# A change to a kernel

A Trainium2 kernel in raw Bass. Each change is traced through the code before it is run; then its result is given, and at the end why.

## The inputs

From the reference program:

~~~python
kernel_name = 'mk_gnn_preln_d4_gnn_r32_810f37'
~~~

The reference program's inputs, by name, type and shape:

~~~text
x: float32 [3125, 16]
src: int32 [103125]
dst: int32 [103125]
edge_attr_16: float32 [103125, 16]
L0_gnn_W1: float32 [16, 64]
L0_gnn_b1: float32 [64]
L0_gnn_W2: float32 [64, 64]
L0_gnn_b2: float32 [64]
L0_gnn_W3: float32 [64, 16]
L0_gnn_b3: float32 [16]
L1_gnn_pre_w1: float32 [16, 256]
L1_gnn_pre_b1: float32 [256]
L1_gnn_pre_w2: float32 [256, 256]
L1_gnn_pre_b2: float32 [256]
L1_gnn_conv_w: float32 [256, 256]
L1_gnn_conv_b: float32 [256]
L1_gnn_post_w1: float32 [512, 256]
L1_gnn_post_b1: float32 [256]
L1_gnn_post_w2: float32 [256, 16]
L1_gnn_post_b2: float32 [16]
L3_gnn_W_msg: float32 [16, 256]
L3_gnn_b_msg: float32 [256]
L3_gnn_W_attn: float32 [16, 256]
L3_gnn_b_attn: float32 [256]
~~~

## The kernel

This version passes the check below. Parts that the changes do not touch are left out, as marked.

~~~python
from contextlib import ExitStack
import concourse.bass as bass
from concourse import mybir
F32 = mybir.dt.float32
BF16 = mybir.dt.bfloat16
I32 = mybir.dt.int32
ALU = mybir.AluOpType
ACT = mybir.ActivationFunctionType
X = mybir.AxisListType.X
P = 128
NODES = 3125
EDGES = 103125
F = 16
TILES = -(-NODES // P)
NPAD = TILES * P
EPAD = -(-EDGES // P) * P
HID0 = 64
HID1 = 256
LN_EPS = 1e-5
W = 16
STRIPS = -(-(NODES + 1) // W)
COLS = STRIPS * W
GROUP = 2 * P
GROUPS = EPAD // GROUP
PAIRS = GROUPS + STRIPS - 1
RUNS = 2
HOTS = 5
BODY = 8 * HOTS
# ... lines 29 to 31 left out
PAIR_TILES = -(-TURNS * BODY // P)
QW = TILES * W
HALFQ = QW // 2
BANKS = 8
CHUNKS = 7
CW = COLS // CHUNKS
SLOTS = 4
GSTEPS = -(-(EPAD + (SLOTS - 1) * (NODES + 1)) // (SLOTS * P))
GTOTAL = GSTEPS * P
BG = 5
BLK = BG * SLOTS
BLOCKS = GSTEPS // BG
TURN = 4
TURNS_IN_CHUNK = 4
CH = F * F
ROW = 3 * CH
KE = 2 * F
# ... lines 49 to 57 stand in the diff
    def __init__(self, eng, sem):
        self.eng, self.sem, self.n = eng, sem, 0
    def add(self, ins):
        ins.then_inc(self.sem, 1)
        self.n += 1
    def then(self, ins):
        self.add(ins)
        self.wait_all()
    def wait_all(self):
        self.eng.wait_ge(self.sem, self.n)
def bc(ap, axis, n):
    shape = list(ap.shape)
    shape.insert(axis, n)
    return ap.unsqueeze(axis).broadcast_to(shape)
def program(nc, io, out):
    with ExitStack() as ctx:
        def sem(name):
            return ctx.enter_context(nc.semaphore(name))
        def dram(name, shape, dt):
            return nc.dram_tensor(name, shape, dt, kind="Internal").ap()
        keep = {
            "last_row": ctx.enter_context(nc.sbuf_tensor("last_row", [P, TILES], I32)),
            "x": ctx.enter_context(nc.sbuf_tensor("x_sb", [P, TILES, F], F32)),
            "ident": ctx.enter_context(nc.sbuf_tensor("ident", [P, P], F32)),
            "ones": ctx.enter_context(nc.sbuf_tensor("ones", [P, P], F32)),
# ... lines 83 to 97 left out
        with ExitStack() as graph:
            keep["edges"] = graph.enter_context(nc.sbuf_tensor("edges", [P, TILES, COLS + W], BF16))
            keep["deg"] = graph.enter_context(nc.sbuf_tensor("deg", [P, 3, TILES], F32))
            keep["indeg"] = graph.enter_context(nc.sbuf_tensor("indeg", [P, TILES], F32))
            keep["missing"] = graph.enter_context(nc.sbuf_tensor("missing", [P, GORDER, SLOTS], BF16))
            build_edges(nc, io, keep, d, sem)
            degrees(nc, io, keep, d, sem)
            with nc.sbuf_tensor("start", [P, GORDER], I32) as keep["start"]:
                with ExitStack() as fetching:
                    fetch = Fetch(nc, fetching, io, keep, d, sem)
# ... lines 108 to 114 stand in the diff
def build_edges(nc, io, keep, d, sem):
    ident, ones, edges = keep["ident"], keep["ones"], keep["edges"]
    with ExitStack() as ctx:
        def sb(name, shape, dt=F32):
            return ctx.enter_context(nc.sbuf_tensor(name, shape, dt))
# ... lines 120 to 128 left out
        with ExitStack() as prep:
            def tb(name, shape, dt=F32):
                return prep.enter_context(nc.sbuf_tensor(name, shape, dt))
# ... lines 132 to 153 left out
            tr = prep.enter_context(nc.psum_tensor("tr", [P, PAIR_TILES, 4, P], F32))
# ... lines 155 to 263 left out
        acc = ctx.enter_context(nc.psum_tensor("acc", [P, BANKS, 512], F32))
# ... lines 265 to 314 left out
def degrees(nc, io, keep, d, sem):
    ident, ones, edges, deg, indeg = (keep[n] for n in ("ident", "ones", "edges", "deg", "indeg"))
    with ExitStack() as ctx:
        def sb(name, shape, dt=F32):
            return ctx.enter_context(nc.sbuf_tensor(name, shape, dt))
# ... lines 320 to 323 left out
        turned = ctx.enter_context(nc.psum_tensor("turned", [P, TILES], F32))
        g_ready, g_sum, g_row, g_turn, g_raw, g_sqrt, g_dve, g_x = (
            sem(n) for n in ("g_ready", "g_sum", "g_row", "g_turn", "g_raw", "g_sqrt", "g_dve", "g_x"))
        with nc.Block() as block:
            @block.sync
            def _(sp):
                sp.dma_start(keep["x"][:, :, :], io["x"].rearrange("(t p) f -> p t f", p=P)).then_inc(g_x, 16)
                sp.wait_ge(g_x, 16)
            @block.tensor
            def _(pe):
                pe.wait_ge(g_ready, 1)
                times_edges(pe, nc, sums, [lambda k: ones_b[:, :]], edges, g_sum)
                pe.wait_ge(g_row, CHUNKS + 1)
                for t in range(TILES):
                    ins = nc.tensor.matmul(turned[:, t:t + 1], colsum[0:1, t * P:(t + 1) * P], ones[0:1, 0:1],
                                           start=True, stop=True)
                ins.then_inc(g_turn, 1)
            @block.vector
            def _(dve):
# ... lines 343 to 354 left out
                v.add(nc.vector.reciprocal(deg[:, 0, :], raw[:, 0, :]))
                v.then(nc.vector.reciprocal(deg[:, 2, :], raw[:, 1, :]))
            @block.scalar
            def _(act):
                act.wait_ge(g_raw, 1)
# ... lines 360 to 394 stand in the diff
        def sb(name, shape, dt=F32):
            return ctx.enter_context(nc.sbuf_tensor(name, shape, dt))
        upto, before = sb("upto", [P, P]), sb("before", [P, P])
        laneI, lane = sb("q_laneI", [P, 256], I32), sb("q_lane", [P, 256], BF16)
        numberI, number = sb("numberI", [P, GSTEPS], I32), sb("number", [P, GSTEPS])
# ... lines 400 to 403 left out
        total, cum, gend = sb("q_total", [P, TILES]), sb("q_cum", [P, TILES]), sb("gend", [P, TILES])
        hi, hiI, lo, off = (sb("q_hi", [P, TILES]), sb("q_hiI", [P, TILES], I32), sb("q_lo", [P, TILES]),
# ... lines 406 to 411 left out
        small = ctx.enter_context(nc.psum_tensor("q_small", [P, 2, TILES], F32))
# ... lines 413 to 513 left out
def layer_norm(dve, v, x, h, mean, cen, need_sqrt, sqrt_done, count):
# ... lines 515 to 518 left out
    v.then(dve.tensor_reduce(mean[:, :], h[:, :, :], X, ALU.add))
    dve.tensor_scalar(mean[:, :], mean[:, :], 1.0 / F, LN_EPS, ALU.mult, ALU.add).then_inc(need_sqrt, 1)
    dve.wait_ge(sqrt_done, count)
    v.then(dve.reciprocal(mean[:, :], mean[:, :]))
    v.then(dve.tensor_tensor(h[:, :, :], cen[:, :, :], bc(mean[:, :], 2, F), ALU.mult))
    v.then(dve.tensor_scalar(h[:, :, :], h[:, :, :], 0.0, None, ALU.max))
def split3(dve, v, value, rest, parts):
# ... lines 526 to 532 stand in the diff
        for g, lhs in enumerate(groups):
            for k in range(TILES):
                ins = nc.tensor.matmul(out[:, bass.ds(n, 1), 0:CW], lhs(k), edges[:, k, bass.ds(n * CW, CW)],
# ... lines 536 to 682 stand in the diff
                v.then(nc.vector.tensor_tensor(x[:, :, :], x[:, :, :], h, ALU.add))
def layer1_nodes(nc, io, keep, d, sem, fetch):
    ident, edges, x = keep["ident"], keep["edges"], keep["x"]
    PART = 5
# ... lines 687 to 692 stand in the diff
        h, cen, mean = sb("h1", [P, TILES, F]), sb("cen1", [P, TILES, F]), sb("mean1", [P, TILES])
        w1, w2, wc = sb("pre_w1", [F, HID1]), sb("pre_w2", [P, 2, HID1]), sb("conv_w", [P, 2, HID1])
        b1, b2, bconv = sb("pre_b1", [P, 2]), sb("pre_b2", [P, 2]), sb("conv_b", [P, HID1])
        hT, a1T, h2T = sb("hT", [F, PN]), sb("a1T", [P, 2, PN]), sb("h2T_part", [P, 2, PN])
        m, rest = sb("m", [P, PART, HID1]), sb("m_rest", [P, PART, HID1])
# ... lines 698 to 705 stand in the diff
                sp.dma_start(w1[:, :], io["L1_gnn_pre_w1"]).then_inc(n_w, 16)
                sp.dma_start(w2[:, :, :], io["L1_gnn_pre_w2"].rearrange("(k p) n -> p k n", p=P)).then_inc(n_w, 16)
                sp.dma_start(wc[:, :, :], io["L1_gnn_conv_w"].rearrange("(k p) n -> p k n", p=P)).then_inc(n_w, 16)
                sp.dma_start(b1[:, :], io["L1_gnn_pre_b1"]).then_inc(n_w, 16)
                sp.dma_start(b2[:, :], io["L1_gnn_pre_b2"]).then_inc(n_w, 16)
                sp.dma_start(bconv[:, :], io["L1_gnn_conv_b"].rearrange("(a n) -> a n", a=1).broadcast_to([P, HID1])
                             ).then_inc(n_w, 16)
                for c in range(ROUNDS):
                    sp.wait_ge(n_h2T, 2 * (c + 1))
                    sp.dma_start(d["h2T"][:, :, c * PN:(c + 1) * PN].rearrange("k p n -> p k n"), h2T[:, :, :]
                                 ).then_inc(n_dh, 16)
                    sp.wait_ge(n_split, c + 1)
# ... lines 718 to 733 stand in the diff
                pe.wait_ge(n_h, 1)
                for c in range(ROUNDS):
                    if c:
                        pe.wait_ge(n_h2T, 2 * c)
                    for t in range(PART):
                        ins = nc.tensor.transpose(high[0:F, t // 4, (t % 4) * P:(t % 4 + 1) * P],
                                                  h[:, c * PART + t, :], ident[:, :])
# ... lines 741 to 790 left out
            def _(dve):
# ... lines 792 to 799 left out
                for c in range(ROUNDS):
# ... lines 801 to 807 left out
                    nc.vector.tensor_scalar(m[:, :, :], m[:, :, :], 0.0, None, ALU.max).then_inc(n_read, 1)
                    dve.wait_ge(n_read, c + 1)
                    if c:
                        dve.wait_ge(n_dm, 32 * c)
                    v.then(nc.vector.tensor_copy(parts[:, :, 0, :], m[:, :, :]))
                    v.then(nc.vector.tensor_tensor(rest[:, :, :], m[:, :, :], parts[:, :, 0, :], ALU.subtract))
# ... lines 814 to 820 stand in the diff
    with ExitStack() as ctx:
        def sb(name, shape, dt=F32):
            return ctx.enter_context(nc.sbuf_tensor(name, shape, dt))
        parts = sb("msg_parts", [P, 2, TILES, 3, P], BF16)
        stage = sb("agg_stage", [P, CW])
        got = [sb(f"got_order{v}", [P, TURN, SLOTS, KE]) for v in range(2)]
        efT = [sb(f"efT{v}", [SLOTS * KE, TURN, P]) for v in range(2)]
        rowsum, raw = keep["indeg"], deg[:, 1, :]
        acc = ctx.enter_context(nc.psum_tensor("acc1", [P, CHUNKS, 512], F32))
        tr = ctx.enter_context(nc.psum_tensor("tr1", [SLOTS * KE, TURN, P], F32))
        m_load = [sem("m_load0"), sem("m_load1")]
        m_store, m_sum, m_evac, m_dve, m_raw, m_sqrt = (sem("m_" + n) for n in "store sum evac dve raw sqrt".split())
# ... lines 833 to 838 stand in the diff
                do(n + f * CHUNKS)
        def gathered(eng, j, r):
            eng.wait_ge(u_load[r % 2], (j * 2 + (r // 2 + 1)) * 16)
# ... lines 842 to 849 stand in the diff
                load(0, 0)
                load(1, 1)
                def chunk(f, j):
                    for r in range(TURNS_IN_CHUNK):
                        turn = j * TURNS_IN_CHUNK + r
                        sp.wait_ge(y_evac, turn + 1)
                        if r < TURNS_IN_CHUNK - 2 or not isinstance(j, int) or j < 2 * CHUNKS - 1:
                            sp.wait_ge(y_copied, turn + 1)
                            load(turn + 2, r % 2)
                        groups = bass.ds(j * (TURNS_IN_CHUNK * TURN) + r * TURN, TURN)
                        sp.dma_start(d["ef_order"][:, groups, :], efT[r % 2][:, :, :]).then_inc(u_stored[r % 2], 16)
# ... lines 861 to 867 stand in the diff
                    chunk(1, n + CHUNKS)
                chunk(1, 2 * CHUNKS - 1)
# ... lines 870 to 875 stand in the diff
                    if f:
                        pe.wait_ge(m_evac, j - f * CHUNKS + 1)
# ... lines 878 to 890 stand in the diff
                                        tr[:, g, :], got[r % 2][:, g, :, :].rearrange("p c k -> p (c k)"), ident[:, :])
                                turned.then_inc(y_turned, 1)
                                r += 1
# ... lines 894 to 900 stand in the diff
                    later = not isinstance(j, int) or j > 0
                    for r in range(TURNS_IN_CHUNK):
                        act.wait_ge(y_turned, j * TURNS_IN_CHUNK + (r + 1))
                        if r >= 2 or later:
                            act.wait_ge(u_stored[r % 2], (j * 2 + r // 2) * 16)
                        nc.scalar.copy(efT[r % 2][:, :, :], tr[:, :, :]).then_inc(y_evac, 1)
# ... lines 907 to 917 left out
            def _(dve):
                def chunk(j):
                    for r in range(TURNS_IN_CHUNK):
# ... lines 921 to 928 left out
                        turn = j * TURNS_IN_CHUNK + r
# ... lines 930 to 944 left out
    ident, x = keep["ident"], keep["x"]
    with ExitStack() as ctx:
        def sb(name, shape, dt=F32):
            return ctx.enter_context(nc.sbuf_tensor(name, shape, dt))
        w1, w2 = sb("post_w1", [P, 4, HID1]), sb("post_w2", [P, 2, F])
        b1, b2 = sb("post_b1", [P, 2]), sb("post_b2", [F, 1])
# ... lines 951 to 1015 left out
            def _(dve):
                nc.vector.memset(oT[:, COLS:NPAD], 0.0).then_inc(p_tail, 1)
                dve.wait_ge(p_x, 1)
                v = Line(dve, p_dve)
                v.then(nc.vector.tensor_tensor(x[:, :, :], x[:, :, :],
                                               xps[:, :].rearrange("p (t f) -> p t f", f=F), ALU.add))
def layer2(nc, io, keep, d, sem):
    ident, ones, edges, deg, x = (keep[n] for n in ("ident", "ones", "edges", "deg", "x"))
    with ExitStack() as ctx:
        def sb(name, shape, dt=F32):
            return ctx.enter_context(nc.sbuf_tensor(name, shape, dt))
        parts = sb("parts2", [P, TILES, P], BF16)
        h, cen, mean = sb("h_2", [P, TILES, F]), sb("cen2", [P, TILES, F]), sb("mean2", [P, TILES])
        agg = sb("agg2", [3 * F, NPAD])
        sel = sb("sel2", [3 * F, F])
        blank = sb("blank", [1, 2 * CH])
        acc = ctx.enter_context(nc.psum_tensor("acc2", [P, CHUNKS, 512], F32))
        small = ctx.enter_context(nc.psum_tensor("small2", [P, TILES * F], F32))
        r_sel, r_dve, r_sq, r_sqd, r_parts, r_agg, r_evac, r_small, r_h, r_st, r_blank = (
            sem("r_" + s) for s in "sel dve sq sqd parts agg evac small h st blank".split())
        with nc.Block() as block:
# ... lines 1037 to 1047 left out
            def _(pool):
                nc.gpsimd.memset(blank[:, :], 0.0).then_inc(r_blank, 1)
                pool.wait_ge(r_blank, 1)
                nc.gpsimd.memset(blank[:, 0:2 * CH].rearrange("p (i a o) -> p i a o", a=2, o=F)[:, :, 0, :], 1.0
                                 ).then_inc(r_blank, 1)
# ... lines 1053 to 1063 left out
            def _(act):
                for n in range(2):
                    act.wait_ge(r_sq, n + 1)
                    nc.scalar.activation(mean[:, :], mean[:, :], ACT.Sqrt).then_inc(r_sqd, 1)
                    if n == 0:
                        for c in range(CHUNKS):
                            act.wait_ge(r_agg, c + 1)
                            nc.scalar.copy(agg[:, c * CW:(c + 1) * CW], acc[0:3 * F, c, 0:CW]).then_inc(r_evac, 1)
            @block.vector
            def _(dve):
                v = Line(dve, r_dve)
                v.add(nc.vector.memset(parts[:, :, :], 0.0))
# ... lines 1076 to 1082 stand in the diff
                                               bc(deg[:, 2, :], 2, F), ALU.mult))
                v.then(nc.vector.tensor_tensor(x[:, :, :], x[:, :, :], h[:, :, :], ALU.add))
                layer_norm(dve, v, x, h, mean, cen, r_sq, r_sqd, 2)
                nc.vector.tensor_copy(cen[:, :, :], h[:, :, :]).then_inc(r_h, 1)
class Steps:
    def __init__(self, eng, sem):
        self.eng, self.sem, self.n = eng, sem, 0
    def add(self, ins):
        ins.then_inc(self.sem, 1)
        self.n += 1
        return self.n
    def wait(self, n):
        self.eng.wait_ge(self.sem, n)
    def then(self, ins):
        self.wait(self.add(ins))
# ... lines 1098 to 1101 left out
def attention(nc, io, keep, d, sem, out):
    ident, ones, x = keep["ident"], keep["ones"], keep["x"]
    with ExitStack() as ctx:
        def sb(name, shape, dt=F32, c=ctx):
            return c.enter_context(nc.sbuf_tensor(name, shape, dt))
# ... lines 1107 to 1116 left out
        def sb(name, shape, dt=F32):
            return ctx.enter_context(nc.sbuf_tensor(name, shape, dt))
# ... lines 1119 to 1123 left out
        before, this, after = (ids[:, n, :] for n in range(3))
        with nc.Block() as block:
            @block.sync
            def _(sp):
                for n in range(3):
                    sp.dma_start(ids[:, n, :], d["node_wide"][n:n + GTOTAL].rearrange("(p j) -> p j", p=P)
                                 ).then_inc(k_load, 16)
                sp.wait_ge(k_load, 48)
            @block.gpsimd
            def _(pool):
                nc.gpsimd.iota(headI[:, :], [[1, 1]], base=-1, channel_multiplier=GSTEPS).then_inc(k_head, 1)
# ... lines 1135 to 1160 left out
    src, ident = keep["src"], keep["ident"]
# ... lines 1162 to 1173 left out
        def sb(name, shape, dt=F32):
            return ctx.enter_context(nc.sbuf_tensor(name, shape, dt))
# ... lines 1176 to 1185 left out
        pairs = sb("pairs", [P, BG, 2 * F, F])
# ... lines 1187 to 1247 left out
                def gather(u, b, copies):
                    pool.wait_ge(a_gix[u], copies)
                    pool.sem_inc(a_go, 1)
                    for s in range(BLK):
                        nc.gpsimd.indirect_dma_start(
                            out=hs[u][:, s, :], out_offset=None, in_=d["h_table"],
                            in_offset=bass.IndirectOffsetOnAxis(ap=gix[u][:, s:s + 1], axis=0)).then_inc(a_gather[u], 16)
# ... lines 1255 to 1289 left out
                    def add(g):
                        if before is not None:
                            summed(u, before, g)
# ... lines 1293 to 1526 left out
    ident, ones = keep["ident"], keep["ones"]
    with ExitStack() as ctx:
        def sb(name, shape, dt=F32):
            return ctx.enter_context(nc.sbuf_tensor(name, shape, dt))
# ... lines 1531 to 1534 left out
        cols = sb("cols", [P, 12, P])
        sh = sb("sh", [P, 2, P])
        tmp = sb("mtmp", [P, 2, 4, P])
        acc = sb("macc", [P, 2, 2, P])
# ... lines 1539 to 1574 left out
            def _(act):
                for n in range(2):
                    act.wait_ge(j_in, n + 1)
                    nc.scalar.activation(tmp[:, :, 2 * n:2 * n + 2, :], tmp[:, :, 2 * n:2 * n + 2, :], ACT.Exp
                                         ).then_inc(j_exp, 1)
# ... lines 1580 to 1634 left out
    ROUNDS = TILES // PART
    full = NODES // P
    with ExitStack() as ctx:
        def sb(name, shape, dt=F32):
            return ctx.enter_context(nc.sbuf_tensor(name, shape, dt))
# ... lines 1640 to 1652 left out
            def _(sp):
                sp.wait_ge(z_dve, ROUNDS)
                sp.dma_start(out[0:full * P, :].rearrange("(t p) f -> p t f", p=P), x[:, 0:full, :]).then_inc(z_out, 16)
                sp.dma_start(out[full * P:NODES, :], x[0:NODES - full * P, full, :]).then_inc(z_out, 16)
                sp.wait_ge(z_out, 32)
# ... lines 1658 to 1718 left out
    io = {k[3:]: nc.dram_tensor(k, v.shape, mb.dt.from_np(v.dtype), kind="ExternalInput").ap()
          for k, v in arrays.items()}
# ... lines 1721 to 1723 left out
~~~

## The check

Each version is built for the chip and then run in the instruction-level simulator with its race detector on. The run must end, and the outputs must be finite and agree with the reference within bounds. A version can fail by a data race, a semaphore race, a deadlock, NaN or inf, wrong values, a read of memory that it has not written, or a refusal by the build. The simulator fills memory that was never written with NaN and refuses most reads of bytes that still belong to an earlier tile.

## Change 1, to the kernel above

~~~diff
--- before.py
+++ after.py
@@ -49,9 +49,15 @@
 SPARE = NPAD - 1
 GORDER = 2 * CHUNKS * TURNS_IN_CHUNK * TURN
 BIG = 1e30
-FETCH0 = GORDER // TURN // 2 - 5
+TURNS_ALL = GORDER // TURN
+FETCH0, FETCH1 = 23, 38
+FRONT = (CHUNKS + 1) // 2
+BACK = CHUNKS - FRONT
+FRONT_TILES = FRONT * CW // P
 FAR = 1 << 20
 assert EPAD % GROUP == 0 and COLS % CHUNKS == 0 and GSTEPS % BG == 0 and BLOCKS % 2 == 0
+assert FRONT_TILES * P == FRONT * CW and BACK * CW < (TILES - FRONT_TILES) * P <= FRONT * CW
+assert (TURNS_ALL - FETCH1) * TURN % (W // 2) == 0 and (TURNS_ALL - FETCH1) * TURN <= TILES * W // 2
 assert GORDER >= GSTEPS and GSTEPS <= 256 and (2 * CHUNKS) * (COLS // (2 * CHUNKS)) == COLS
 assert PAIR_TILES * P >= TURNS * BODY and QW <= 512 and 2 * HALFQ <= 512
 class Line:
@@ -108,7 +114,7 @@
                     edge_groups(nc, io, keep, d, sem)
                     layer0(nc, io, keep, d, sem, fetch)
                     layer1_nodes(nc, io, keep, d, sem, fetch)
-            layer1_sum(nc, io, keep, d, sem)
+            layer1_sum(nc, io, keep, d, sem, fetch)
             layer1_post(nc, io, keep, d, sem)
             layer2(nc, io, keep, d, sem)
         attention(nc, io, keep, d, sem, out)
@@ -360,35 +366,30 @@
                 nc.scalar.activation(raw[:, :, :], raw[:, :, :], ACT.Sqrt).then_inc(g_sqrt, 1)
                 act.wait_ge(g_sqrt, 1)
 class Fetch:
-    PAIRS = GORDER // TURN // 2
+    ROOMS = 3
     def __init__(self, nc, ctx, io, keep, d, sem):
         self.nc, self.edge_rows, self.start, self.edges_order = nc, io["edge_rows"], keep["start"], d["edges_order"]
-        self.ix = [ctx.enter_context(nc.sbuf_tensor(f"ix{v}", [P, TURN], I32)) for v in range(2)]
-        self.got = [ctx.enter_context(nc.sbuf_tensor(f"got{v}", [P, TURN, SLOTS * KE], F32)) for v in range(2)]
-        self.gathered = [sem("y_gather0"), sem("y_gather1")]
-        self.stored = [sem("y_stored0"), sem("y_stored1")]
-        self.y_idx, self.y_go = sem("y_idx"), sem("y_go")
-    def gather(self, pool, i, v):
-        nc = self.nc
-        nc.gpsimd.tensor_copy(self.ix[v][:, :], self.start[:, bass.ds(i * (2 * TURN) + v * TURN, TURN)]
-                              ).then_inc(self.y_idx, 1)
-        pool.wait_ge(self.y_idx, i * 2 + (v + 1))
-        pool.sem_inc(self.y_go, 1)
+        self.got = [ctx.enter_context(nc.sbuf_tensor(f"got{v}", [P, TURN, SLOTS * KE], F32)) for v in range(self.ROOMS)]
+        self.gathered = [sem(f"y_gather{v}") for v in range(self.ROOMS)]
+        self.stored = [sem(f"y_stored{v}") for v in range(self.ROOMS)]
+    def index(self, g):
+        return self.start[:, g:g + 1]
+    def gather(self, pool, turn, index, got):
+        v, n = turn % self.ROOMS, turn // self.ROOMS
+        if n:
+            pool.wait_ge(self.stored[v], 16 * n)
         for g in range(TURN):
-            nc.gpsimd.indirect_dma_start(
-                out=self.got[v][:, g, :], out_offset=None, in_=self.edge_rows,
-                in_offset=bass.IndirectOffsetOnAxis(ap=self.ix[v][:, g:g + 1], axis=0)).then_inc(self.gathered[v], 16)
-    def gather_again(self, pool, i, v):
-        pool.wait_ge(self.gathered[v], i * (16 * TURN))
-        pool.wait_ge(self.stored[v], i * 16)
-        self.gather(pool, i, v)
-    def store(self, sp, i, v):
-        sp.wait_ge(self.gathered[v], i * (16 * TURN) + 16 * TURN)
-        sp.dma_start(self.edges_order[bass.ds(i * (2 * P) + v * P, P), :],
-                     self.got[v][:, :, :].rearrange("p g n -> p (g n)")).then_inc(self.stored[v], 16)
-    def wait_stored(self, sp, pairs):
-        for v in range(2):
-            sp.wait_ge(self.stored[v], 16 * pairs)
+            self.nc.gpsimd.indirect_dma_start(
+                out=got[v][:, g, :], out_offset=None, in_=self.edge_rows,
+                in_offset=bass.IndirectOffsetOnAxis(ap=index(turn * TURN + g), axis=0)).then_inc(self.gathered[v], 16)
+    def store(self, eng, turn, got):
+        v, n = turn % self.ROOMS, turn // self.ROOMS
+        eng.wait_ge(self.gathered[v], 16 * TURN * (n + 1))
+        eng.dma_start(self.edges_order[turn * P:(turn + 1) * P, :],
+                      got[v][:, :, :].rearrange("p g n -> p (g n)")).then_inc(self.stored[v], 16)
+    def wait_stored(self, sp, turns):
+        for v in range(self.ROOMS):
+            sp.wait_ge(self.stored[v], 16 * len(range(v, turns, self.ROOMS)))
 def edge_groups(nc, io, keep, d, sem):
     ones, indeg, start, missing = keep["ones"], keep["indeg"], keep["start"], keep["missing"]
     with ExitStack() as ctx:
@@ -526,7 +527,7 @@
     v.then(dve.tensor_copy(parts[0], value))
     v.then(dve.tensor_tensor(rest, value, parts[0], ALU.subtract))
     v.then(dve.tensor_copy(parts[1], rest))
-    v.then(dve.tensor_tensor(parts[2], rest, parts[1], ALU.subtract))
+    return dve.tensor_tensor(parts[2], rest, parts[1], ALU.subtract)
 def times_edges(pe, nc, out, groups, edges, done):
     last = len(groups) - 1
     with pe.Fori(0, CHUNKS) as n:
@@ -536,147 +537,200 @@
                                        start=(g == 0 and k == 0), stop=(g == last and k == TILES - 1))
         ins.then_inc(done, 1)
 def layer0(nc, io, keep, d, sem, fetch):
-    ident, ones, edges, deg, x = (keep[n] for n in ("ident", "ones", "edges", "deg", "x"))
+    ident, edges, deg, x = (keep[n] for n in ("ident", "edges", "deg", "x"))
     dis = deg[:, 0, :]
     with ExitStack() as ctx:
         def sb(name, shape, dt=F32):
             return ctx.enter_context(nc.sbuf_tensor(name, shape, dt))
-        parts = sb("parts", [P, TILES, 2 * P], BF16)
+        parts = sb("parts", [P, TILES, 3 * HID0], BF16)
         y = sb("y", [P, TILES, HID0])
         rest = sb("rest", [P, TILES, HID0])
-        mean = sb("mean", [P, TILES])
+        mean, dis2, root = sb("mean", [P, TILES]), sb("dis2", [P, TILES]), sb("root", [P, TILES])
         agg = sb("agg", [P, NPAD])
-        w1, w2, w3 = sb("w1", [3 * F, HID0]), sb("w2", [2 * HID0, HID0]), sb("w3", [HID0, F])
-        sel = sb("sel", [3 * F, F])
-        b1, b2, b3 = sb("b1", [P, HID0]), sb("b2", [P, HID0]), sb("b3", [P, F])
+        w1, w2, w3 = sb("w1", [HID0 + 3 * F, HID0]), sb("w2", [2 * HID0, HID0]), sb("w3", [HID0, F])
+        sel = sb("sel", [HID0 + 3 * F, F])
+        b1, b2, b3 = sb("b1", [P, HID0]), sb("b2", [TILES, HID0]), sb("b3", [P, F])
+        rootT = sb("rootT", [TILES, P])
         h = rest[:, :, 0:F]
         cen = rest[:, :, F:2 * F]
-        h2T = sb("h2T_sb", [HID0, 4 * P])
+        bias2 = y[0:TILES, :, :]
         acc = ctx.enter_context(nc.psum_tensor("acc0", [P, CHUNKS, 512], F32))
         small = ctx.enter_context(nc.psum_tensor("small0", [P, 512], F32))
-        (c_w, c_dve, c_sq, c_sqd, c_parts, c_agg, c_evac, c_small, c_used) = (
-            sem(n) for n in ("c_w", "c_dve", "c_sq", "c_sqd", "c_parts", "c_agg", "c_evac", "c_small", "c_used"))
-        G1 = [range(t, min(t + 8, TILES)) for t in range(0, TILES, 8)]
-        G3 = [range(t, min(t + 4, TILES)) for t in range(0, TILES, 4)]
+        (c_w, c_dve, c_sq, c_sqd, c_root, c_turned, c_rootT, c_parts, c_agg, c_evac, c_small, c_used, c_bias, c_z,
+         c_relu) = (sem("c_" + n) for n in "w dve sq sqd root turned rootT parts agg evac small used bias z relu".split())
+        GROUP_TILES = [range(t, min(t + 7, TILES)) for t in range(0, TILES, 7)]
+        NG = len(GROUP_TILES)
+        LOADS = 18
+        PASS1, PASS2 = FRONT, FRONT + CHUNKS
+        def cw(n):
+            return slice(n * CW, (n + 1) * CW)
+        def node_cols(t):
+            low, at = (0, t) if t < FRONT_TILES else (HID0, t - FRONT_TILES)
+            return slice(low, low + 3 * F), slice(at * P, (at + 1) * P)
         with nc.Block() as block:
             @block.sync
             def _(sp):
-                for a in range(3):
-                    sp.dma_start(w1[a * F:(a + 1) * F, :], io["L0_gnn_W1"]).then_inc(c_w, 16)
-                    sp.dma_start(sel[a * F:(a + 1) * F, :], ident[0:F, 0:F]).then_inc(c_w, 16)
+                for low in (0, HID0):
+                    for a in range(3):
+                        at = slice(low + a * F, low + (a + 1) * F)
+                        sp.dma_start(w1[at, :], io["L0_gnn_W1"]).then_inc(c_w, 16)
+                        sp.dma_start(sel[at, :], ident[0:F, 0:F]).then_inc(c_w, 16)
                 for a in range(2):
                     sp.dma_start(w2[a * HID0:(a + 1) * HID0, :], io["L0_gnn_W2"]).then_inc(c_w, 16)
                 sp.dma_start(w3[:, :], io["L0_gnn_W3"]).then_inc(c_w, 16)
                 for b, name in ((b1, "L0_gnn_b1"), (b2, "L0_gnn_b2"), (b3, "L0_gnn_b3")):
                     sp.dma_start(b[:, :], io[name].rearrange("(a n) -> a n", a=1).broadcast_to(list(b.shape))
                                  ).then_inc(c_w, 16)
-                with sp.Fori(0, FETCH0) as i:
-                    for v in range(2):
-                        fetch.store(sp, i, v)
-                sp.wait_ge(c_w, 16 * 12)
-                fetch.wait_stored(sp, FETCH0)
+                for turn in range(FETCH0):
+                    fetch.store(sp, turn, fetch.got)
+                sp.wait_ge(c_w, 16 * LOADS)
             @block.gpsimd
             def _(pool):
-                for v in range(2):
-                    fetch.gather(pool, 0, v)
-                with pool.Fori(1, FETCH0) as i:
-                    for v in range(2):
-                        fetch.gather_again(pool, i, v)
+                for turn in range(FETCH0):
+                    fetch.gather(pool, turn, fetch.index, fetch.got)
             @block.scalar
             def _(act):
+                def evacuate(count, rows, n):
+                    act.wait_ge(c_agg, count)
+                    nc.scalar.activation(agg[0:rows, cw(n)], acc[0:rows, n, 0:CW], ACT.Copy).then_inc(c_evac, 1)
                 act.wait_ge(c_sq, 1)
                 nc.scalar.activation(mean[:, :], mean[:, :], ACT.Sqrt).then_inc(c_sqd, 1)
-                for rnd, rows in ((0, 3 * F), (1, P), (2, 3 * F)):
-                    for n in range(CHUNKS):
-                        act.wait_ge(c_agg, rnd * CHUNKS + n + 1)
-                        nc.scalar.activation(agg[0:rows, n * CW:(n + 1) * CW], acc[0:rows, n, 0:CW],
-                                             ACT.Copy).then_inc(c_evac, 1)
-                act.wait_ge(c_evac, 3 * CHUNKS)
+                for n in range(FRONT):
+                    evacuate(n + 1, P if n < BACK else HID0, n)
+                for n in range(CHUNKS + 1):
+                    if n < CHUNKS:
+                        evacuate(PASS1 + n + 1, P, n)
+                    if n:
+                        act.wait_ge(c_z, n)
+                        nc.scalar.activation(agg[0:HID0, cw(n - 1)], acc[0:HID0, n - 1, 0:CW], ACT.Relu
+                                             ).then_inc(c_relu, 1)
+                for n in range(FRONT):
+                    evacuate(PASS2 + n + 1, P if n < BACK else HID0, n)
+                act.wait_ge(c_evac, PASS2 + FRONT)
             @block.tensor
             def _(pe):
-                lo = lambda k: parts[:, k, 0:P]
-                hi = lambda k: parts[:, k, P:2 * P]
+                def beside(k):
+                    for n in range(FRONT):
+                        ins = nc.tensor.matmul(acc[0:HID0, n, 0:CW], parts[:, k, 0:HID0], edges[:, k, cw(n)],
+                                               start=(k == 0), stop=(k == TILES - 1))
+                        if n < BACK:
+                            ins = nc.tensor.matmul(acc[HID0:P, n, 0:CW], parts[:, k, 0:HID0], edges[:, k, cw(FRONT + n)],
+                                                   start=(k == 0), stop=(k == TILES - 1))
+                        if k == TILES - 1:
+                            ins.then_inc(c_agg, 1)
+                def second(k):
+                    for n in range(0, CHUNKS, 2):
+                        both = range(n, min(n + 2, CHUNKS))
+                        def two_parts():
+                            for a in both:
+                                ins = nc.tensor.matmul(acc[:, a, 0:CW], parts[:, k, 0:2 * HID0], edges[:, k, cw(a)],
+                                                       start=(k == 0), stop=(k == TILES - 1))
+                                if k == TILES - 1:
+                                    ins.then_inc(c_agg, 1)
+                        if k == 0:
+                            two_parts()
+                        for a in both:
+                            low = (a - n) * HID0
+                            nc.tensor.matmul(acc[low:low + HID0, a, 0:CW], parts[:, k, 2 * HID0:3 * HID0],
+                                             edges[:, k, cw(a)], start=False, stop=False)
+                        if k:
+                            two_parts()
+                def first_layer(g):
+                    for i, t in enumerate(GROUP_TILES[g]):
+                        rows, cols = node_cols(t)
+                        ins = nc.tensor.matmul(small[:, i * HID0:(i + 1) * HID0], agg[rows, cols], w1[rows, :],
+                                               start=True, stop=True)
+                    ins.then_inc(c_small, 1)
+                def second_layer(n):
+                    nc.tensor.matmul(acc[0:HID0, n, 0:CW], w2[:, :], agg[:, cw(n)], start=True, stop=False)
+                    for t in range(n * CW // P, ((n + 1) * CW - 1) // P + 1):
+                        a, e = max(n * CW, t * P), min((n + 1) * CW, (t + 1) * P)
+                        ins = nc.tensor.matmul(acc[0:HID0, n, a - n * CW:e - n * CW], bias2[:, t, :],
+                                               rootT[:, a - t * P:e - t * P], start=False, stop=((n + 1) * CW <= (t + 1) * P))
+                    ins.then_inc(c_z, 1)
+                def third_layer(g):
+                    for t in GROUP_TILES[g]:
+                        ins = nc.tensor.matmul(small[:, t * F:(t + 1) * F], agg[0:HID0, t * P:(t + 1) * P], w3[:, :],
+                                               start=True, stop=True)
+                    ins.then_inc(c_small, 1)
+                pe.wait_ge(c_root, 1)
+                nc.tensor.transpose(small[0:TILES, 0:P], root[:, :], ident[:, :]).then_inc(c_turned, 1)
                 pe.wait_ge(c_parts, 1)
-                times_edges(pe, nc, acc, [lo], edges, c_agg)
-                pe.wait_ge(c_w, 16 * 12)
-                pe.wait_ge(c_evac, CHUNKS)
-                for g, tiles in enumerate(G1):
-                    if g:
-                        pe.wait_ge(c_used, g)
+                for k in range(TILES):
+                    beside(k)
+                pe.wait_ge(c_w, 16 * LOADS)
+                pe.wait_ge(c_rootT, 1)
+                pe.wait_ge(c_evac, 2)
+                first_layer(0)
+                pe.wait_ge(c_used, 1)
+                pe.wait_ge(c_evac, FRONT)
+                first_layer(1)
+                for g, tiles in enumerate(GROUP_TILES):
+                    pe.wait_ge(c_parts, 2 + g)
+                    for k in tiles:
+                        second(k)
+                    if g + 2 < NG:
+                        pe.wait_ge(c_used, g + 2)
+                        first_layer(g + 2)
+                pe.wait_ge(c_bias, 1)
+                for n in range(CHUNKS):
+                    pe.wait_ge(c_evac, PASS1 + n + 1)
+                    second_layer(n)
+                    if n and n % 2 == 0:
+                        pe.wait_ge(c_relu, n)
+                        third_layer(n // 2 - 1)
+                pe.wait_ge(c_relu, CHUNKS)
+                third_layer(NG - 1)
+                for g, tiles in enumerate(GROUP_TILES):
+                    pe.wait_ge(c_parts, 2 + NG + g)
+                    for k in tiles:
+                        beside(k)
+                for g, tiles in enumerate(GROUP_TILES):
+                    pe.wait_ge(c_evac, PASS2 + (2, FRONT, FRONT, FRONT)[g])
                     for t in tiles:
-                        ins = nc.tensor.matmul(small[:, (t % 8) * HID0:(t % 8 + 1) * HID0],
-                                               agg[0:3 * F, t * P:(t + 1) * P], w1[:, :], start=True, stop=True)
-                    ins.then_inc(c_small, 1)
-                pe.wait_ge(c_parts, 2)
-                times_edges(pe, nc, acc, [lo, hi], edges, c_agg)
-                pe.wait_ge(c_evac, 2 * CHUNKS)
-                n1 = len(G1)
-                for g, tiles in enumerate(G1):
-                    pe.wait_ge(c_used, n1 + g)
-                    for t in tiles:
-                        ins = nc.tensor.matmul(small[:, (t % 8) * HID0:(t % 8 + 1) * HID0],
-                                               agg[:, t * P:(t + 1) * P], w2[:, :], start=True, stop=True)
-                    ins.then_inc(c_small, 1)
-                for g, tiles in enumerate(G3):
-                    pe.wait_ge(c_used, 2 * n1 + 2 * g)
-                    for t in tiles:
-                        ins = nc.tensor.transpose(small[0:HID0, (t % 4) * P:(t % 4 + 1) * P], y[:, t, :], ident[:, :])
-                    ins.then_inc(c_small, 1)
-                    pe.wait_ge(c_used, 2 * n1 + 2 * g + 1)
-                    for t in tiles:
-                        ins = nc.tensor.matmul(small[:, (t % 4) * F:(t % 4 + 1) * F],
-                                               h2T[:, (t % 4) * P:(t % 4 + 1) * P], w3[:, :], start=True, stop=True)
-                    ins.then_inc(c_small, 1)
-                pe.wait_ge(c_parts, 3)
-                times_edges(pe, nc, acc, [lo], edges, c_agg)
-                pe.wait_ge(c_evac, 3 * CHUNKS)
-                for t in range(TILES):
-                    ins = nc.tensor.matmul(small[:, t * F:(t + 1) * F], agg[0:3 * F, t * P:(t + 1) * P], sel[:, :],
-                                           start=True, stop=True)
+                        rows, cols = node_cols(t)
+                        ins = nc.tensor.matmul(small[:, t * F:(t + 1) * F], agg[rows, cols], sel[rows, :],
+                                               start=True, stop=True)
                 ins.then_inc(c_small, 1)
             @block.vector
             def _(dve):
                 v = Line(dve, c_dve)
-                v.add(nc.vector.memset(parts[:, :, :], 0.0))
+                nc.vector.reciprocal(root[:, :], dis).then_inc(c_root, 1)
+                v.add(nc.vector.tensor_tensor(dis2[:, :], dis, dis, ALU.mult))
+                v.add(nc.vector.memset(parts[:, :, 3 * F:HID0], 0.0))
                 v.add(nc.vector.memset(agg[:, COLS:NPAD], 0.0))
+                v.add(nc.vector.memset(agg[:, BACK * CW:(TILES - FRONT_TILES) * P], 0.0))
                 layer_norm(dve, v, x, h, mean, cen, c_sq, c_sqd, 1)
                 v.then(nc.vector.tensor_tensor(y[:, :, 0:F], h, bc(dis, 2, F), ALU.mult))
-                split3(dve, v, y[:, :, 0:F], cen, [parts[:, :, a * F:(a + 1) * F] for a in range(3)])
-                nc.vector.tensor_copy(mean[:, :], dis).then_inc(c_parts, 1)
-                dve.wait_ge(c_w, 16 * 12)
-                small_count = 0
-                for rnd, b in ((0, b1), (1, b2)):
-                    for g, tiles in enumerate(G1):
-                        a, e = tiles[0], tiles[-1] + 1
-                        small_count += 1
-                        dve.wait_ge(c_small, small_count)
-                        part = y[:, a:e, :]
-                        v.then(nc.vector.tensor_tensor(
-                            part, small[:, 0:(e - a) * HID0].rearrange("p (t f) -> p t f", f=HID0),
-                            bc(dis[:, a:e], 2, HID0), ALU.mult))
-                        v.then(nc.vector.tensor_tensor(part, part, bc(b[:, :], 1, e - a), ALU.add))
-                        nc.vector.tensor_scalar(part, part, 0.0, None, ALU.max).then_inc(c_used, 1)
-                    if rnd == 0:
-                        dve.wait_ge(c_used, len(G1))
-                        v.then(nc.vector.tensor_tensor(y[:, :, :], y[:, :, :], bc(dis, 2, HID0), ALU.mult))
-                        split3(dve, v, y[:, :, :], rest[:, :, :],
-                               [parts[:, :, a * HID0:(a + 1) * HID0] for a in range(3)])
-                        nc.vector.tensor_copy(mean[:, :], dis).then_inc(c_parts, 1)
-                for g, tiles in enumerate(G3):
+                split3(dve, v, y[:, :, 0:F], cen, [parts[:, :, a * F:(a + 1) * F] for a in range(3)]
+                       ).then_inc(c_parts, 1)
+                dve.wait_ge(c_turned, 1)
+                nc.vector.tensor_copy(rootT[:, :], small[0:TILES, 0:P]).then_inc(c_rootT, 1)
+                dve.wait_ge(c_w, 16 * LOADS)
+                for g, tiles in enumerate(GROUP_TILES):
                     a, e = tiles[0], tiles[-1] + 1
-                    small_count += 1
-                    dve.wait_ge(c_small, small_count)
-                    nc.vector.tensor_copy(h2T[:, 0:(e - a) * P], small[0:HID0, 0:(e - a) * P]).then_inc(c_used, 1)
-                    small_count += 1
-                    dve.wait_ge(c_small, small_count)
-                    nc.vector.tensor_tensor(h[:, a:e, :], small[:, 0:(e - a) * F].rearrange("p (t f) -> p t f", f=F),
-                                            bc(dis[:, a:e], 2, F), ALU.mult).then_inc(c_used, 1)
-                dve.wait_ge(c_used, 2 * len(G1) + 2 * len(G3))
-                v.add(nc.vector.memset(parts[:, :, 3 * F:2 * P], 0.0))
-                split3(dve, v, h, cen, [parts[:, :, a * F:(a + 1) * F] for a in range(3)])
-                nc.vector.tensor_copy(mean[:, :], dis).then_inc(c_parts, 1)
-                small_count += 1
-                dve.wait_ge(c_small, small_count)
+                    part, some = y[:, a:e, :], bc(dis[:, a:e], 2, HID0)
+                    dve.wait_ge(c_small, g + 1)
+                    nc.vector.tensor_tensor(part, small[:, 0:(e - a) * HID0].rearrange("p (t f) -> p t f", f=HID0), some,
+                                            ALU.mult).then_inc(c_used, 1)
+                    dve.wait_ge(c_used, g + 1)
+                    v.then(nc.vector.tensor_tensor(part, part, bc(b1[:, :], 1, e - a), ALU.add))
+                    v.then(nc.vector.scalar_tensor_tensor(part, part, 0.0, some, ALU.max, ALU.mult))
+                    split3(dve, v, part, rest[:, a:e, :],
+                           [parts[:, a:e, k * HID0:(k + 1) * HID0] for k in range(3)]).then_inc(c_parts, 1)
+                dve.wait_ge(c_parts, 1 + NG)
+                nc.vector.tensor_tensor(bias2, bc(ident[0:TILES, 0:TILES], 2, HID0), bc(b2[:, :], 1, TILES), ALU.mult
+                                        ).then_inc(c_bias, 1)
+                for g, tiles in enumerate(GROUP_TILES):
+                    a, e = tiles[0], tiles[-1] + 1
+                    dve.wait_ge(c_small, NG + g + 1)
+                    v.add(nc.vector.memset(parts[:, a:e, 3 * F:HID0], 0.0))
+                    v.then(nc.vector.tensor_tensor(h[:, a:e, :],
+                                                   small[:, a * F:e * F].rearrange("p (t f) -> p t f", f=F),
+                                                   bc(dis2[:, a:e], 2, F), ALU.mult))
+                    split3(dve, v, h[:, a:e, :], cen[:, a:e, :],
+                           [parts[:, a:e, k * F:(k + 1) * F] for k in range(3)]).then_inc(c_parts, 1)
+                dve.wait_ge(c_small, 2 * NG + 1)
                 v.then(nc.vector.tensor_tensor(h, small[:, 0:TILES * F].rearrange("p (t f) -> p t f", f=F),
                                                bc(dis, 2, F), ALU.mult))
                 v.then(nc.vector.tensor_tensor(h, h, bc(b3[:, :], 1, TILES), ALU.add))
@@ -687,6 +741,7 @@
     PN = PART * P
     HALF = PN // 2
     ROUNDS = TILES // PART
+    PER = (FETCH1 - FETCH0) // ROUNDS
     with ExitStack() as ctx:
         def sb(name, shape, dt=F32):
             return ctx.enter_context(nc.sbuf_tensor(name, shape, dt))
@@ -698,8 +753,8 @@
         parts = sb("m_parts", [P, PART, 3, HID1], BF16)
         low = ctx.enter_context(nc.psum_tensor("low1", [P, 4, 512], F32))
         high = ctx.enter_context(nc.psum_tensor("high1", [P, 4, 512], F32))
-        (n_w, n_dve, n_sq, n_sqd, n_h, n_tr, n_hT, n_a, n_a1, n_h2, n_h2T, n_m, n_read, n_split, n_dh, n_dm) = (
-            sem("n_" + s) for s in "w dve sq sqd h tr hT a a1 h2 h2T m read split dh dm".split())
+        (n_w, n_dve, n_sq, n_sqd, n_h, n_tr, n_hT, n_a, n_a1, n_h2, n_h2T, n_m, n_read, n_split, n_dh, n_dm, n_left) = (
+            sem("n_" + s) for s in "w dve sq sqd h tr hT a a1 h2 h2T m read split dh dm left".split())
         with nc.Block() as block:
             @block.sync
             def _(sp):
@@ -718,16 +773,19 @@
                     for f in range(2):
                         sp.dma_start(d["msg"][f, :, c * PART:(c + 1) * PART, :, :],
                                      parts[:, :, :, f * P:(f + 1) * P]).then_inc(n_dm, 16)
-                    for v in range(2):
-                        fetch.store(sp, FETCH0 + c, v)
+                    for turn in range(FETCH0 + c * PER, FETCH0 + (c + 1) * PER):
+                        fetch.store(sp, turn, fetch.got)
                 sp.wait_ge(n_dh, 16 * ROUNDS)
                 sp.wait_ge(n_dm, 32 * ROUNDS)
-                fetch.wait_stored(sp, fetch.PAIRS)
+                fetch.wait_stored(sp, FETCH1)
             @block.gpsimd
             def _(pool):
-                for c in range(ROUNDS):
-                    for v in range(2):
-                        fetch.gather_again(pool, FETCH0 + c, v)
+                left = edges[:, 0:(TURNS_ALL - FETCH1) * TURN // (W // 2), COLS:COLS + W].bitcast(I32)
+                nc.gpsimd.tensor_copy(left, fetch.start[:, FETCH1 * TURN:GORDER].rearrange("p (t i) -> p t i", i=W // 2)
+                                      ).then_inc(n_left, 1)
+                for turn in range(FETCH0, FETCH1):
+                    fetch.gather(pool, turn, fetch.index, fetch.got)
+                pool.wait_ge(n_left, 1)
             @block.tensor
             def _(pe):
                 pe.wait_ge(n_w, 16 * 6)
@@ -814,7 +872,8 @@
                     v.then(nc.vector.tensor_copy(parts[:, :, 1, :], rest[:, :, :]))
                     nc.vector.tensor_tensor(parts[:, :, 2, :], rest[:, :, :], parts[:, :, 1, :], ALU.subtract
                                             ).then_inc(n_split, 1)
-def layer1_sum(nc, io, keep, d, sem):
+def layer1_sum(nc, io, keep, d, sem, fetch):
+    SECOND = CHUNKS - 1
     edges, deg, ident = keep["edges"], keep["deg"], keep["ident"]
     src_order, missing = keep["src"], keep["missing"]
     SCOLS = COLS // (2 * CHUNKS * TURNS_IN_CHUNK)
@@ -833,6 +892,13 @@
         u_load = [sem("u_load0"), sem("u_load1")]
         u_stored = [sem("u_stored0"), sem("u_stored1")]
         y_turned, y_evac, y_copied, y_masked = (sem("u_" + n) for n in "turned evac copied masked".split())
+        lent = parts[:, 1, :, :, :].rearrange("p t a n -> p (t a n)")
+        words = 2 * TURN * SLOTS * KE
+        room = [lent[:, v * words:(v + 1) * words].bitcast(F32).rearrange("p (g n) -> p g n", g=TURN)
+                for v in range(fetch.ROOMS)]
+        def left(g):
+            at, k = divmod(g - FETCH1 * TURN, W // 2)
+            return edges[:, at, COLS + 2 * k:COLS + 2 * k + 2].bitcast(I32)
         def chunks(eng, f, do):
             do(f * CHUNKS)
             with eng.Fori(1, CHUNKS) as n:
@@ -842,8 +908,7 @@
         with nc.Block() as block:
             @block.sync
             def _(sp):
-                for f in range(2):
-                    sp.dma_start(parts[:, f, :, :, :], d["msg"][f]).then_inc(m_load[f], 16)
+                sp.dma_start(parts[:, 0, :, :, :], d["msg"][0]).then_inc(m_load[0], 16)
                 def load(turn, v):
                     sp.dma_start(got[v][:, :, :, :].rearrange("p g c k -> p (g c k)"),
                                  d["edges_order"][bass.ds(turn * P, P), :]).then_inc(u_load[v], 16)
@@ -861,7 +926,11 @@
                     sp.wait_ge(m_evac, j + 1)
                     sp.dma_start(d["aggT"][f, :, bass.ds((j - f * CHUNKS) * CW, CW)], stage[:, :]).then_inc(m_store, 16)
                 chunk(0, 0)
-                with sp.Fori(1, CHUNKS) as n:
+                with sp.Fori(1, SECOND) as n:
+                    chunk(0, n)
+                fetch.wait_stored(sp, TURNS_ALL)
+                sp.dma_start(parts[:, 1, :, :, :], d["msg"][1]).then_inc(m_load[1], 16)
+                with sp.Fori(SECOND, CHUNKS) as n:
                     chunk(0, n)
                 chunk(1, CHUNKS)
                 with sp.Fori(1, CHUNKS - 1) as n:
@@ -870,6 +939,13 @@
                 sp.wait_ge(m_store, 16 * 2 * CHUNKS)
                 for s in u_stored:
                     sp.wait_ge(s, 16 * CHUNKS * TURNS_IN_CHUNK)
+            @block.gpsimd
+            def _(pool):
+                for turn in range(FETCH1, TURNS_ALL):
+                    fetch.gather(pool, turn, left, room)
+                    if turn > FETCH1:
+                        fetch.store(pool, turn - 1, room)
+                fetch.store(pool, TURNS_ALL - 1, room)
             @block.tensor
             def _(pe):
                 def chunk(f, j):
@@ -878,13 +954,14 @@
                     n, r = 0, 0
                     for a in range(3):
                         for k in range(TILES):
-                            ins = nc.tensor.matmul(acc[:, bass.ds(j - f * CHUNKS, 1), 0:CW], parts[:, f, k, a, :],
-                                                   edges[:, k, bass.ds((j - f * CHUNKS) * CW, CW)],
+                            at = j - f * CHUNKS
+                            ins = nc.tensor.matmul(acc[:, at, 0:CW], parts[:, f, k, a, :],
+                                                   edges[:, k, at * CW:(at + 1) * CW],
                                                    start=(n == 0), stop=(n == 3 * TILES - 1))
                             n += 1
                             if n == (r + 1) * 3 * TILES // TURNS_IN_CHUNK - 4:
                                 pe.wait_ge(y_masked, j * TURNS_IN_CHUNK + (r + 1))
-                                if r or not isinstance(j, int) or j > 0:
+                                if r or j > 0:
                                     pe.wait_ge(y_evac, j * TURNS_IN_CHUNK + r)
                                 for g in range(TURN):
                                     turned = nc.tensor.transpose(
@@ -894,7 +971,8 @@
                     ins.then_inc(m_sum, 1)
                 for f in range(2):
                     pe.wait_ge(m_load[f], 16)
-                    chunks(pe, f, lambda j: chunk(f, j))
+                    for j in range(f * CHUNKS, (f + 1) * CHUNKS):
+                        chunk(f, j)
             @block.scalar
             def _(act):
                 def chunk(j):
@@ -1076,7 +1154,7 @@
                 v.add(nc.vector.memset(agg[:, COLS:NPAD], 0.0))
                 layer_norm(dve, v, x, h, mean, cen, r_sq, r_sqd, 1)
                 v.then(nc.vector.tensor_tensor(h[:, :, :], h[:, :, :], bc(deg[:, 1, :], 2, F), ALU.mult))
-                split3(dve, v, h[:, :, :], cen[:, :, :], [parts[:, :, a * F:(a + 1) * F] for a in range(3)])
+                v.then(split3(dve, v, h[:, :, :], cen[:, :, :], [parts[:, :, a * F:(a + 1) * F] for a in range(3)]))
                 nc.vector.tensor_copy(mean[:, :], deg[:, 1, :]).then_inc(r_parts, 1)
                 dve.wait_ge(r_small, 1)
                 v.then(nc.vector.tensor_tensor(h[:, :, :], small[:, :].rearrange("p (t f) -> p t f", f=F),
~~~

### Trace

1. Diff by hunk.
 - Constants: TURNS_ALL 56, FETCH0/FETCH1 23/38 turns, FRONT 4, BACK 3, FRONT_TILES 14, new asserts.
 - `Fetch`: three rooms `got0..2`, sems `y_gather*`/`y_stored*`; `ix`, `y_idx`, `y_go` removed.
 - `split3` returns its last instruction.
 - `layer0` rewritten: banks `acc0` (7) and `small0` (1), buffers `root`, `rootT`, `dis2`, `bias2`, sems `c_*`.
 - `layer1_nodes`: fetch turns 23..37; saves remaining indices in `edges[..., COLS:]`.
 - `layer1_sum`: gathers turns 38..55 into `parts[:, 1]`; late second load; PE loop unrolled.
 - `layer2`: `v.then(split3(...))`.

2. Constants. TILES=25, COLS=3136, CW=448, GORDER=224. 14·128=1792=4·448; 1344<1408≤1792; 18·4=72 is a multiple of 8 and at most 200. All asserts hold.

3. Space. Besides the common keep, `layer1_sum` holds 38400+1792+4096+4096=48384 bytes, unchanged and passing. `layer1_nodes` now holds 40180+6144 (rooms)+896 (`start`)=47220. `layer0` holds about 44.3 KB with rooms and `start`. Both stay under the passing peak.

4. Fetch rooms. Turn 3: v=0, n=1, waits `stored[0]`≥16. Turn 23: v=2, n=7, waits 112, which turns 2,5,…,20 supply. Turn 38: v=2, n=12, waits 192 from turns 2..35. Does dropping `wait_stored` at the end of `layer0` lose an order? The rooms outlive it, and each later gather waits on its own room's stores. `wait_stored(FETCH1)` ends `layer1_nodes` before the rooms are freed.

5. Saved indices. `start[:, 152:224]` as [P,9,8] goes to `edges[:, 0:9, COLS:COLS+W].bitcast(I32)`; byte offset 6272 and row 6304 are multiples of 4. `left(223)`: divmod(71,8)=(8,7), inside. `pool.wait_ge(n_left, 1)` orders the write before the later offset reads. The printed matmuls read only columns below COLS. Uses of `edges` in left-out lines of `layer1_nodes` are not shown.

6. `layer1_sum` lending. Three rooms take 3072 of 9600 bf16. Pool order is gather 38, gather 39, store 38, gather 40, store 39, gather 41 (waits `stored[2]`≥208, met by store 38): no cycle. SP chunks 0..5 load turns up to 25, below 38. Then `fetch.wait_stored(sp, TURNS_ALL)` requires 19, 19 and 18 stores before overwriting `parts[:, 1]` and loading later turns. PE waits `m_load[1]`. Its unrolled indices give the same banks and counts.

7. `layer0`, first pass. `root` is turned into `small[0:25]`, copied to `rootT`; PE waits `c_rootT` before reusing `small`. `beside` writes `acc[0:64,n]` and `acc[64:128,n]`, disjoint quadrants, so each start flag clears only its own. `memset(parts[:, :, 3 * F:HID0])` and the `agg` memsets finish under the waits in `layer_norm`, before `c_parts` 1. `c_evac` reaches 4 before `second` restarts the banks. Weight loads: 12+2+1+3=18=LOADS.

8. Second pass. At k=0 the full-width start comes first, then the thirds accumulate; at k=24 the thirds precede the incrementing matmul. Thirds land in either 64-row half, and both halves of `w2` are equal, so the sum is right. `first_layer(2)` waits `c_used` 2 and `first_layer(3)` waits 3: DVE has left `small` each time.

9. Bias and ReLU. `relu(z·W2 + b2·root)` times `dis2` equals the old product. At n=6 the bias tiles are 21..24, the last being columns 3072..3136 with stop set. ACT evacuates bank n before awaiting `c_z` n, so `second_layer` always gets its `c_evac`. PE awaits `c_relu` 2, 4, 6, 7: no cycle.

10. Third layer and `small`. PE writes `small[:, t*F:(t+1)*F]`: group 0 in columns 0:112, then 112:224, 224:336, 336:400. `small0` is [P,512] F32, a single bank. DVE after `dve.wait_ge(c_small, NG + g + 1)` reads `small[:, a * F:e * F]`. Does anything hold `third_layer(g+1)` until that read ends? The final trips on PE are `second_layer(6)`, `c_relu` 6, `third_layer(2)` (`c_small` 7), `c_relu` 7, `third_layer(3)`. `c_relu` comes only from ACT reading `acc`. The DVE read of group 2 signals only through `c_parts`, which PE awaits after all the third layers. The old loop had `c_used` waits here; they are gone.

11. Consequence. PE may write columns 336:400 while DVE reads 224:336 on the same partitions. The bytes differ, but the Trainium skill's PSUM page says any two engines on one bank and quadrant at once collide, even at disjoint columns. The ReLU of bank 6 may run during `third_layer(2)`, so `third_layer(3)` can follow at once, just when DVE starts on group 2. Groups 0 and 1 are also unordered, though two `second_layer` calls lie between.

12. Last projection. Tiles 13 and 14 use rows 0:48 and 64:112 into the same `small` bank with no completion wait between them. The PSUM page warns of concurrent different row tiles there, a second smaller exposure. PE awaited `c_parts` 9 first, so DVE is out of `small`.

13. Padding. `agg[64:112, 1344:1408]` is not zeroed again after the second pass fills it. These are nodes 3136..3199, and the stale values are finite. Real outputs come from nodes below 3125, so no visible wrong value follows. Counts: `c_small` 4+4+1=9, `c_parts` 1+4+4=9, `c_evac` 4+7+4=15, all matching.

14. Weighing. Fetch, lending, arithmetic and counts close. What stays open is the unordered PE-write against DVE-read of the single `small0` bank in the third layer, with the row-tile change behind it. No byte overlaps, so the outcome turns on the detector working by bank. The forecast is a PSUM bank conflict, held with moderate confidence.

Verdict before the run: it fails with a data race (chance of passing: 47 in 100).

### Result

The version failed with a data race.

~~~text
PsumBankConflict: PSUM bank conflict (core 0): PE WRITE(small0) and the earlier DVE READ(small0) both use PSUM bank 7, partitions 0-31, and nothing orders them: the earlier instruction is DVE instruction #1582 and engine PE is only synchronized with DVE instructions through #1580.
Prior Instruction I-3885 : DVE TensorTensor out=[dt.float32@rest_set:[[1600, 128], [64, 7], [1, 16]]] in=[dt.float32@small0_set:[[512, 128], [1, 112]], dt.float32@dis2_set:[[25, 128], [1, 7], [0, 16]]] op=AluOpType.mult  update:S[c_dve]++1
Current Instruction I-3548 :  PE Matmult wait:S[c_relu]>=4 out=[dt.float32@small0_set+112:[[512, 128], [1, 16]]] in=[dt.float32@w3_set:[[16, 64], [1, 16]], dt.float32@agg_set+896:[[3200, 64], [1, 128]]] start_tensor_calc=True stop_tensor_calc=True tile_size=(64, 128) tile_position=(0, 0) 
~~~

## Trying a fix

Step 10 found this: the PE write at `small0_set+112` is `third_layer(1)`, waiting only `c_relu` 4; DVE #1582 reads group 0's 112 columns in bank 7. PE needs a `c_used` count from that read. Step 12's unwaited row-tile change gets a completion wait too.

~~~diff
--- before.py
+++ after.py
@@ -650,4 +650,6 @@
                     ins.then_inc(c_z, 1)
                 def third_layer(g):
+                    if g:
+                        pe.wait_ge(c_used, NG + g)
                     for t in GROUP_TILES[g]:
                         ins = nc.tensor.matmul(small[:, t * F:(t + 1) * F], agg[0:HID0, t * P:(t + 1) * P], w3[:, :],
@@ -688,9 +690,10 @@
                 for g, tiles in enumerate(GROUP_TILES):
                     pe.wait_ge(c_evac, PASS2 + (2, FRONT, FRONT, FRONT)[g])
+                    pe.wait_ge(c_small, 2 * NG + g)
                     for t in tiles:
                         rows, cols = node_cols(t)
                         ins = nc.tensor.matmul(small[:, t * F:(t + 1) * F], agg[rows, cols], sel[rows, :],
                                                start=True, stop=True)
-                ins.then_inc(c_small, 1)
+                    ins.then_inc(c_small, 1)
             @block.vector
             def _(dve):
@@ -726,10 +729,11 @@
                     dve.wait_ge(c_small, NG + g + 1)
                     v.add(nc.vector.memset(parts[:, a:e, 3 * F:HID0], 0.0))
-                    v.then(nc.vector.tensor_tensor(h[:, a:e, :],
-                                                   small[:, a * F:e * F].rearrange("p (t f) -> p t f", f=F),
-                                                   bc(dis2[:, a:e], 2, F), ALU.mult))
+                    nc.vector.tensor_tensor(h[:, a:e, :],
+                                            small[:, a * F:e * F].rearrange("p (t f) -> p t f", f=F),
+                                            bc(dis2[:, a:e], 2, F), ALU.mult).then_inc(c_used, 1)
+                    dve.wait_ge(c_used, NG + g + 1)
                     split3(dve, v, h[:, a:e, :], cen[:, a:e, :],
                            [parts[:, a:e, k * F:(k + 1) * F] for k in range(3)]).then_inc(c_parts, 1)
-                dve.wait_ge(c_small, 2 * NG + 1)
+                dve.wait_ge(c_small, 3 * NG)
                 v.then(nc.vector.tensor_tensor(h, small[:, 0:TILES * F].rearrange("p (t f) -> p t f", f=F),
                                                bc(dis, 2, F), ALU.mult))
~~~

`third_layer(g)` now waits `c_used` 5, 6, 7, each raised by the DVE read of the group before, which needs only the preceding `c_small`, so no cycle arises. The memset is still covered by the waits in `split3`. The last projection raises `c_small` to 9 through 12, and DVE awaits 12. The remaining risk is a fault that this one hid, above all in the lent rooms of `layer1_sum` or the left-out lines. Chance of passing: 73 in 100.

The patched version stopped with an error in the simulator.

~~~text
RuntimeError: Attempt to update semaphore #127 y_stored2 in software dma but it must start at 0 and instead its value is 192
~~~

### A second try, on top of the first

The bank conflict no longer shows; a fault that it hid now does. The first try's cause stands. The message rejects a software DMA that raises `y_stored2` from 192 where the semaphore must start at 0. SP's stores of turns 2, 5, ..., 35 gave it 12·16=192, from hardware-generated DMAs. Turn 38 is also room 2 (38 % 3), but `fetch.store(pool, turn - 1, room)` issues its store from Pool, which generates descriptors in software. That line, with the closing Pool store, set the fault off; `y_gather*` is raised only from Pool. A repair needs fresh semaphores for Pool, or SP as the issuer throughout. SP keeps the counts of `gather` and `wait_stored` unchanged. Its chunks 0 to 5, unrolled, take three stores each: 18 turns, 38 to 55.

~~~diff
--- before.py
+++ after.py
@@ -879,4 +879,6 @@
 def layer1_sum(nc, io, keep, d, sem, fetch):
     SECOND = CHUNKS - 1
+    PER = (TURNS_ALL - FETCH1) // SECOND
+    assert PER * SECOND == TURNS_ALL - FETCH1
     edges, deg, ident = keep["edges"], keep["deg"], keep["ident"]
     src_order, missing = keep["src"], keep["missing"]
@@ -930,7 +932,8 @@
                     sp.wait_ge(m_evac, j + 1)
                     sp.dma_start(d["aggT"][f, :, bass.ds((j - f * CHUNKS) * CW, CW)], stage[:, :]).then_inc(m_store, 16)
-                chunk(0, 0)
-                with sp.Fori(1, SECOND) as n:
+                for n in range(SECOND):
                     chunk(0, n)
+                    for turn in range(FETCH1 + n * PER, FETCH1 + (n + 1) * PER):
+                        fetch.store(sp, turn, room)
                 fetch.wait_stored(sp, TURNS_ALL)
                 sp.dma_start(parts[:, 1, :, :, :], d["msg"][1]).then_inc(m_load[1], 16)
@@ -948,7 +951,4 @@
                 for turn in range(FETCH1, TURNS_ALL):
                     fetch.gather(pool, turn, left, room)
-                    if turn > FETCH1:
-                        fetch.store(pool, turn - 1, room)
-                fetch.store(pool, TURNS_ALL - 1, room)
             @block.tensor
             def _(pe):
~~~

Each `y_stored*` is now raised by SP alone, so no software DMA meets a count of 192. Pool's gather 41 waits for store 38, which SP issues after chunk 0 and which needs only gather 38; the pattern repeats without a cycle. SP loads reach turn 25 before `wait_stored(TURNS_ALL)`. `chunk` already ran with plain integers. What remains is a hidden race or wrong value in the lent rooms, the saved indices or left-out code. Chance of passing: 77 in 100.

The patched version passed the check.

The run confirms the pair: the waits on `c_used` order the first fault and SP as sole issuer cures the second; the patched version was not run on a chip. The `c_small` wait, not tested alone, over-orders groups 1 and 3; only the step to group 2 changes row tile. Given up are Pool's own stores and some overlap: SP's next chunk waits for three turns' gathers. "SP as the issuer throughout" was not the sole alternative to fresh semaphores: ACT's DMAs are hardware-generated too. The closing Pool store took no part in the reported error: it is the store of turn 55, on `y_stored1`, and comes after the loop's store of turn 38 that stopped the run.

## Why change 1 failed

First fault: the PSUM page of the Trainium skill has two engines on one bank and quadrant ordered even at disjoint columns. In the old kernel `pe.wait_ge(c_used, 2 * n1 + 2 * g)` of the G3 loop did that. On a chip the page gives `PSUM_COLLISION` and wrong read data when the two accesses overlap in time.

Second fault: a semaphore that software-generated DMAs raise must stand at 0 when the first of them uses it; the skill's DMA page also asks for a dedicated semaphore that is 0 at first DMA use. The old kernel kept the two kinds apart: `sp` issued every printed `fetch.store`, and Pool's DMAs in `Fetch` raised only the gather semaphores. The change generalised `store` to any `eng` and passed `pool`, although the room's count carried on from SP.

The trace in hindsight. Steps 10 and 11 decided the first fault: one bank, and no wait between groups that follows the DVE read. Step 11 put groups 2 and 3 first but also called groups 0 and 1 unordered, the pair reported; the two `second_layer` calls between order nothing.

One false phrase, step 10: "signals only through `c_parts`". The read goes through `v.then` and increments `c_dve`; PE does not await that either, so the finding stands.

Step 14's "Fetch, lending, arithmetic and counts close" was false too. Step 6 checked the Pool stores for cycles and totals, not for which kind of DMA had raised `stored` before.

Step 14's doubt about a detector that works by bank is settled: it does. Step 12's row-tile exposure was never reported by a run; the patched version orders it.

To carry over. When a rewritten loop drops the waits between two engines' accesses to one PSUM bank and quadrant, check for each group that the later access waits, directly or through another engine, for the earlier one to end. When a DMA moves to another issuing engine, check also what its semaphore already holds: a right total is not enough if the first software DMA that raises it must find it at 0.
